# A change to a kernel

A Trainium2 kernel in Tile for eight cores. Each change is traced through the code before it is run; then its result is given, and at the end why.

## The inputs

From the reference program:

~~~python
kernel_name = 'mk_seq_preln_d1_jaxref_r8_9670b2'
~~~

The reference program's inputs, by name, type and shape, before any split over the cores:

~~~text
L0_attn_x: bfloat16 [16, 256, 128]
L0_attn_Wq: bfloat16 [128, 128]
L0_attn_Wk: bfloat16 [128, 128]
L0_attn_Wv: bfloat16 [128, 128]
L0_attn_Wo: bfloat16 [128, 128]
L0_ffn_Wqkv: bfloat16 [6, 128, 3072]
L0_ffn_q_scale: bfloat16 [6, 64]
L0_ffn_k_scale: bfloat16 [6, 64]
L0_ffn_Wo: bfloat16 [6, 1024, 128]
L0_ffn_ln_g: bfloat16 [6, 128]
L0_ffn_ln_b: bfloat16 [6, 128]
L0_ffn_W1: bfloat16 [6, 128, 682]
L0_ffn_b1: bfloat16 [6, 682]
L0_ffn_W2: bfloat16 [6, 341, 128]
L0_ffn_b2: bfloat16 [6, 128]
~~~

## The kernel

This version passes the check below.

~~~python
import contextlib
import math
import ml_dtypes
import numpy as np
from concourse import bass, mybir
from concourse.alu_op_type import AluOpType as Alu
F32 = mybir.dt.float32
BF = mybir.dt.bfloat16
Act = mybir.ActivationFunctionType
AX = mybir.AxisListType
DEPTH = 6
NEG = -1.0e30
def input_shard_spec():
    return {"L0_attn_x": (("core_a", "core_b", "hbm"), None, None)}
def _consts():
    cols = {}
    parts = []
    def add(name, arr):
        a = np.zeros((128, arr.shape[1]), np.float32)
        a[: arr.shape[0]] = arr
        o = sum(p.shape[1] for p in parts)
        cols[name] = (o, arr.shape[1])
        parts.append(a)
    add("ident", np.eye(128))
    add("ones", np.full((128, 128), 1.0 / 128))
    add("center", np.eye(128) - 1.0 / 128)
    p = np.arange(128)
    add("tri", np.where(p[None, :] > p[:, None], NEG, 0))
    E4 = np.zeros((128, 2, 32))
    for which in range(2):
        for half in range(2):
            E4[half * 64:(half + 1) * 64, which, 2 * half + which] = 1
    add("E", E4.reshape(128, 64))
    pm = np.zeros((128, 128))
    pm[p, p ^ 32] = 1
    add("perm", pm)
    m = np.zeros((128, 2, 4, 2, 32), np.float32)
    a = p % 32
    b = np.arange(32)
    m[:, :, :, 0, :] = np.where(b[None, :] < a[:, None], NEG, 0)[:, None, None]
    m[:, :, :, 1, :] = np.where(b[None, :] > a[:, None], NEG, 0)[:, None, None]
    m[:32, 0, :, 0, :] = NEG
    add("lmask", m.reshape(128, 512))
    return np.concatenate(parts, 1).astype(ml_dtypes.bfloat16), cols
def _rope():
    half = np.arange(0, 64, 2, dtype=np.float64)
    inv = 1.0 / 10000.0 ** (half / 64)
    t = np.arange(256, dtype=np.float64)
    fr = t[:, None] * inv[None, :]
    base = (half + 0.4 * 64) / (1.4 * 64)
    power = (t - 128) / 16
    sc = base[None, :] ** power[:, None]
    cos, sin = np.cos(fr), np.sin(fr)
    out = np.zeros((128, 4, 256), np.float32)
    for which in range(2):
        s = sc if which == 0 else 1.0 / sc
        C = np.concatenate([cos * s, cos * s], 1).T
        S = np.concatenate([sin * s, -sin * s], 1).T
        out[:64, 2 * which] = C
        out[64:, 2 * which] = C
        out[:64, 2 * which + 1] = S
        out[64:, 2 * which + 1] = S
    kb = np.full((128, 1), 0.5 * math.log(LNS), np.float32)
    for c in range(4):
        kb[[32 * c, 32 * c + 2]] += math.log(8.0)
    cap = np.full((128, 1), 1e12, np.float32)
    for c in range(4):
        cap[[32 * c, 32 * c + 2]] *= 8.0
    tiny = np.full((128, 1), LNS * 1e-33, np.float32)
    return np.concatenate([out.reshape(128, 1024), kb, cap, tiny], 1).astype(np.float32)
def kernel(tc, ins, outs):
    with contextlib.ExitStack() as es:
        _Kernel(tc, ins, outs, es).run()
CH = [(0, 128), (128, 256), (341, 469), (469, 597), (256, 341), (597, 682)]
LNS = 65536.0
class _Kernel:
    def __init__(self, tc, ins, outs, es):
        self.tc, self.nc, self.ins, self.out = tc, tc.nc, ins, outs[0]
        self.cst = es.enter_context(tc.sbuf_pool(name="cst", bufs=1))
        self.wp = es.enter_context(tc.sbuf_pool(name="wp", bufs=2))
        self.dr = es.enter_context(tc.tile_pool(name="dr", bufs=2, space=bass.MemoryType.DRAM))
        self.ps = es.enter_context(tc.psum_pool(name="ps", bufs=3))
        self.wk = es.enter_context(tc.sbuf_pool(name="wk", bufs=2))
        self.W = {}
        self.cur = 0
        self.last_tab = None
        self.at = [(-1, 0), (-1, 0)]
        self.ready = 0
    def bank(self, tag, name, dt=F32):
        bufs = BANKS[tag]
        return self.ps.tile([128, 512 if dt == F32 else 1024], dt, name="%s_%d" % (name, self.cur), tag="ps_" + tag, bufs=bufs)
    def tab_op(self, ins):
        if self.last_tab is not None:
            self.tc.add_manual_dep(ins.ins, self.last_tab.ins.name, mybir.DependencyInfo(
                mybir.DependencyClass.NoSync, mybir.DependencyReason.DATA), reason="table order")
        self.last_tab = ins
        return ins
    def act(self, *a, **k):
        return self.tab_op(self.nc.scalar.activation(*a, **k))
    def C(self, name, rows=128):
        o, n = self.cc[name]
        return self.cb[:rows, o:o + n]
    def eng(self, e):
        return {"v": self.nc.vector, "p": self.nc.gpsimd, "s": self.nc.scalar}[e]
    def copy(self, e, dst, src):
        if e == "s":
            self.nc.scalar.copy(dst, src)
        else:
            self.eng(e).tensor_copy(dst, src)
    def queue(self, e):
        return {"y": self.nc.sync, "p": self.nc.gpsimd, "s": self.nc.scalar}[e]
    def pc(self, i, l):
        return self.pcol[:, i, l:l + 1]
    def setup(self):
        nc, ins, cst = self.nc, self.ins, self.cst
        cb_np, self.cc = _consts()
        cdram = nc.inline_tensor(cb_np, name="cbf")
        rdram = nc.inline_tensor(_rope(), name="rope")
        self.tab_op(nc.scalar.preload_act_table_set("natural_log_exp_and_others"))
        self.xrow = cst.tile([128, 2, 2, 128], BF, name="xrow")
        self.cb = cst.tile([128, cb_np.shape[1]], BF, name="cb")
        self.w0 = cst.tile([128, 4, 128], BF, name="w0")
        nc.sync.dma_start(self.xrow[:, 0], ins["L0_attn_x"][0, :, :].rearrange("(p i) d -> p i d", i=2))
        nc.scalar.dma_start(self.cb[:, 0:512], cdram[:, 0:512])
        for i, n in enumerate(["Wq", "Wk", "Wv", "Wo"]):
            (nc.sync if i % 2 else nc.scalar).dma_start(self.w0[:, i, :], ins["L0_attn_" + n][:, :])
        nc.sync.dma_start(self.xrow[:, 1], ins["L0_attn_x"][1, :, :].rearrange("(p i) d -> p i d", i=2))
        nc.sync.dma_start(self.cb[:, 512:], cdram[:, 512:])
        prow = cst.tile([6, 64 + 64 + 128 + 128 + 682 + 128], BF, name="prow")
        off = 0
        poff = {}
        for key, src, n in (("qs", "L0_ffn_q_scale", 64), ("ks", "L0_ffn_k_scale", 64), ("g", "L0_ffn_ln_g", 128),
                            ("b", "L0_ffn_ln_b", 128), ("b1", "L0_ffn_b1", 682), ("b2", "L0_ffn_b2", 128)):
            poff[key] = off
            nc.gpsimd.dma_start(prow[:, off:off + n], ins[src][:, :])
            off += n
        self.prow, self.poff = prow, poff
        rope = cst.tile([128, 1027], F32, name="rope")
        self.rope = rope[:, 0:1024].rearrange("p (a b c) -> p a b c", a=2, b=2)
        self.kb = rope[:, 1024:1027]
        self.load_layer(0)
        nc.sync.dma_start(rope[:], rdram[:, :])
        self.load_layer(1)
        self.epsb = cst.tile([128, 1], F32, name="epsb")
        nc.vector.memset(self.epsb[:], 1e-5)
        self.xs = {}
        for b in range(2):
            for k in range(2):
                t = cst.tile([128, 256], BF, name="xs%d%d" % (b, k))
                nc.vector.memset(t[64:128, 0:1], 0.0)
                self.xs[b, k] = t
        self.x1 = [cst.tile([128, 256], F32, name="x1_%d" % b) for b in range(2)]
        self.sres = [cst.tile([128, 256], F32, name="sres%d" % b) for b in range(2)]
        self.mine = [cst.tile([128, 256], BF, name="mine%d" % b) for b in range(2)]
        self.w0T = cst.tile([128, 4, 128], BF, name="w0T")
        self.w0p = cst.tile([128, 2, 16, 32], BF, name="w0p")
        nc.vector.memset(self.w0p[:], 0.0)
    def params(self):
        nc = self.nc
        pst = self.bank("s", "pst")
        self.pcol = self.cst.tile([128, 11, 6], F32, name="pcol")
        self.lnb = self.cst.tile([128, 6], BF, name="lnb")
        specs = [(i, h, k, 0, 64) for i, k in enumerate(("qs", "ks")) for h in (0, 64)]
        specs += [(2, 0, "g", 0, 128), (3, 0, "b", 0, 128), (4, 0, "b2", 0, 128)]
        specs += [(5 + i, 0, "b1", a, b) for i, (a, b) in enumerate(CH)]
        for i, o, k, a, b in specs:
            nc.tensor.matmul(pst[o:o + b - a, i * 6:i * 6 + 6], self.prow[:, self.poff[k] + a:self.poff[k] + b],
                             self.ident[:6, :6], start=True, stop=True)
        nc.vector.tensor_copy(self.pcol[:, 0:9, :], pst[:, 0:54].rearrange("p (a b) -> p a b", b=6))
        nc.vector.tensor_copy(self.pcol[:85, 9:11, :], pst[:85, 54:66].rearrange("p (a b) -> p a b", b=6))
        nc.vector.tensor_copy(self.lnb[:], self.pcol[:, 3, :])
    def load_layer(self, l):
        if l >= DEPTH:
            return
        nc, wp, ins = self.nc, self.wp, self.ins
        q = self.queue(PLACE["wq"] if l > 1 else "y")
        w = {}
        w["qkv"] = wp.tile([128, 3072], BF, name="qkv")
        q.dma_start(w["qkv"][:], ins["L0_ffn_Wqkv"][l, :, :])
        w["o"] = wp.tile([128, 8, 128], BF, name="wo")
        src = ins["L0_ffn_Wo"][l, :, :].rearrange("(g j d) n -> j d g n", g=4, j=4)
        for j in range(4):
            half, k = j // 2, j % 2
            q.dma_start(w["o"][half * 64:half * 64 + 64, k * 4:k * 4 + 4, :], src[j])
        w["1"] = wp.tile([128, 682], BF, name="w1")
        q.dma_start(w["1"][:], ins["L0_ffn_W1"][l, :, :])
        w["2"] = wp.tile([128, 3, 128], BF, name="w2")
        q.dma_start(w["2"][:, 0:2, :], ins["L0_ffn_W2"][l, 0:256, :].rearrange("(c p) n -> p c n", p=128))
        q.dma_start(w["2"][:85, 2, :], ins["L0_ffn_W2"][l, 256:341, :])
        self.W[l] = w
    def prep_layer(self, l, eng):
        if l >= DEPTH:
            return
        self.ready = l + 1
        nc, wp, w = self.nc, self.wp, self.W[l]
        w["tab"] = wp.tile([128, 2, 2, 256], BF, name="tab", bufs=2)
        for i in (1, 0):
            eng.tensor_scalar(w["tab"][:, i], self.rope[:, i], self.pc(i, l), None, Alu.mult)
        w["1g"] = wp.tile([128, 682], BF, name="w1g", bufs=2)
        eng.tensor_scalar(w["1g"][:], w["1"][:], self.pc(2, l), None, Alu.mult)
        pb = self.bank("s", "pb")
        for i, (a, b) in enumerate(CH):
            nc.tensor.matmul(pb[:b - a, i:i + 1], w["1"][:, a:b], self.lnb[:, l:l + 1], start=True, stop=True)
        w["bias"] = wp.tile([128, 6], F32, name="bias")
        nc.vector.tensor_tensor(w["bias"][:, 0:4], pb[:, 0:4], self.pcol[:, 5:9, l], Alu.add)
        nc.vector.tensor_tensor(w["bias"][:85, 4:6], pb[:85, 4:6], self.pcol[:85, 9:11, l], Alu.add)
    def ahead(self):
        n = len(self.W)
        if n < DEPTH and min(self.at) >= (n - 2, len(STEPS) - 1) and self.at[0] >= (n - 1, AHEAD[0]):
            self.load_layer(n)
        n = self.ready
        if 2 <= n < len(self.W) and self.at[0] >= (n - 1, AHEAD[1]):
            self.prep_layer(n, self.eng(PLACE["prep"][2]))
    def layernorm(self, b, src_b, src_sub, out_dt):
        nc, wk = self.nc, self.wk
        pm = self.bank(TAG["pm"], "pm")
        if out_dt == BF:
            nc.tensor.matmul(pm[:, 0:256], self.center, src_b, start=True, stop=True)
            xc = pm[:, 0:256]
        else:
            nc.tensor.matmul(pm[:, 0:256], self.ones, src_b, start=True, stop=True)
            xc = wk.tile([128, 256], out_dt, name="xc%d" % b, bufs=1)
            nc.vector.tensor_tensor(xc[:], src_sub, pm[:, 0:256], Alu.subtract)
        sq = wk.tile([128, 256], BF, name="lnsq%d" % b)
        if out_dt == BF or PLACE["lnsq"][0] == "s":
            nc.scalar.activation(sq[:], xc[:], Act.Square)
        else:
            nc.vector.tensor_tensor(sq[:], xc[:], xc[:], Alu.mult)
        nc.tensor.matmul(pm[:, 256:512], self.ones, sq[:], start=True, stop=True)
        ve = wk.tile([128, 256], F32, name="ve%d" % b, bufs=1)
        self.act(ve[:], pm[:, 256:512], Act.Ln, bias=self.epsb[:])
        rs = wk.tile([128, 256], out_dt, name="rs%s%d" % ("f" if out_dt == F32 else "b", b), bufs=1)
        self.act(rs[:], ve[:], Act.Exp, scale=-0.5)
        return xc, rs
    def shift(self, b, k):
        nc, xs, s = self.nc, self.xs[b, k], self.sres[b]
        self.copy(PLACE["shift"][2 * k], xs[0:64, :], s[0:64, :])
        self.copy(PLACE["shift"][2 * k + 1], xs[64:128, 1:256], s[64:128, 0:255])
        return xs
    def w0_prep(self):
        nc = self.nc
        pw = self.bank("s", "pw", BF)
        for i in range(4):
            nc.tensor.transpose(pw[:, i * 128:(i + 1) * 128], self.w0[:, i, :], self.ident)
        nc.vector.tensor_copy(self.w0T[:], pw[:, 0:512].rearrange("p (a b) -> p a b", a=4))
        nc.vector.tensor_copy(self.w0p[:, :, :, 0:8], self.w0T[:, 0:2, :].rearrange("p a (h d) -> p a h d", d=8))
    def first(self, b):
        nc, wk, ident = self.nc, self.wk, self.ident
        pxt = self.bank("s", "pxt", BF)
        for i in range(2):
            nc.tensor.transpose(pxt[:, i * 128:(i + 1) * 128], self.xrow[:, b, i, :], ident)
        x0 = wk.tile([128, 256], F32, name="x0_%d" % b, bufs=1)
        xb0 = wk.tile([128, 256], BF, name="xb0_%d" % b, bufs=1)
        pv_ = pxt[:, 0:256].rearrange("p (i q) -> p q i", i=2)
        nc.vector.tensor_copy(xb0[:].rearrange("p (q i) -> p q i", i=2), pv_)
        nc.scalar.copy(x0[:].rearrange("p (q i) -> p q i", i=2), pv_)
        yield 1.0
        xc, rs = self.layernorm(b, xb0[:], x0[:], BF)
        xn = wk.tile([128, 256], BF, name="xn0_%d" % b, bufs=1)
        nc.vector.tensor_tensor(xn[:], xc[:], rs[:], Alu.mult)
        yield 1.5
        if b == 0:
            self.w0_prep()
        qkT = wk.tile([128, 2, 4, 256], BF, name="qkT%d" % b, bufs=1, tag="kt%d" % b)
        for g2 in range(2):
            for which in range(2):
                pq = self.bank(TAG["pq"], "pq")
                for k in range(2):
                    g = g2 * 2 + k
                    nc.tensor.matmul(pq[:, k * 256:(k + 1) * 256],
                                     self.w0p[:, which, 4 * g:4 * g + 4, :].rearrange("p a b -> p (a b)"), xn[:],
                                     start=True, stop=True)
                dst = qkT[:, which, 2 * g2:2 * g2 + 2, :].rearrange("p a b -> p (a b)")
                f = 1.0 if which else 1.0 / math.sqrt(8.0)
                if PLACE["qk0"][2 * g2 + which] == "s":
                    nc.scalar.activation(dst, pq[:], Act.Copy, scale=f)
                else:
                    nc.vector.tensor_scalar(dst, pq[:], f, None, Alu.mult)
            yield L0["proj"]
        v9 = wk.tile([128, 2, 16, 9], BF, name="v9_%d" % b, bufs=1)
        nc.gpsimd.memset(v9[:], 1.0)
        pvv = self.bank(TAG["pvv"], "pvv")
        for t in range(2):
            nc.tensor.matmul(pvv[:, t * 128:(t + 1) * 128], xn[:, t * 128:(t + 1) * 128], self.w0T[:, 2, :],
                             start=True, stop=True)
        nc.vector.tensor_copy(v9[:, :, :, 0:8], pvv[:, 0:256].rearrange("p (t h d) -> p t h d", t=2, d=8))
        yield 0.5
        po = self.bank("o", "po0")
        nmx = wk.tile([128, 16, 3], F32, name="nmx%d" % b, bufs=1)
        nm1 = wk.tile([128, 16], F32, name="nm1_%d" % b, bufs=1)
        S, P = {}, {}
        def scores(h):
            s = S[h] = self.bank(TAG["s0"][h % 4], "s0")
            g, j = h // 4, h % 4
            r = slice(32 * j, 32 * j + 8)
            tri2 = self.C("tri").unsqueeze(1).to_broadcast([128, 2, 128])
            nc.tensor.matmul(s[:, 0:512].rearrange("p (a b) -> p a b", b=256)[:, :, 0:128], self.ident, tri2, start=True,
                             stop=False, skip_group_check=True)
            nc.tensor.matmul(s[:, 0:128], qkT[r, 0, g, 0:128], qkT[r, 1, g, 0:128], start=False, stop=False,
                             skip_group_check=True)
            nc.tensor.matmul(s[:, 128:384], qkT[r, 0, g, 128:256], qkT[r, 1, g, 0:256], start=False, stop=True,
                             skip_group_check=True)
            nc.vector.tensor_reduce(nmx[:, h, :], s[:, 0:384].rearrange("p (a b) -> p a b", a=3), AX.X, Alu.max,
                                    negate=True)
            self.eng(PLACE["nm1"][h]).tensor_tensor(nm1[:, h:h + 1], nmx[:, h, 1:2], nmx[:, h, 2:3], Alu.min)
        def soft(h):
            if h % 2 == 0:
                P[h // 2] = wk.tile([128, 1024], BF, name="P0_%d" % b, tag="P%d" % b)[:, 0:768].rearrange("p (a b) -> p a b", a=2)
            p = P[h // 2]
            s = S.pop(h)
            self.act(p[:, h % 2, 0:128], s[:, 0:128], Act.Exp, bias=nmx[:, h, 0:1])
            self.act(p[:, h % 2, 128:384], s[:, 128:384], Act.Exp, bias=nm1[:, h:h + 1])
        def pv(hp):
            p = P.pop(hp)
            ptp = self.bank("s", "ptp", BF)
            for i in range(6):
                nc.tensor.transpose(ptp[:, i * 128:(i + 1) * 128], p[:, i // 3, (i % 3) * 128:(i % 3 + 1) * 128],
                                    ident)
            pt = wk.tile([128, 1280], BF, name="pt0_%d" % b, tag="PT%d" % b)[:, 0:768].rearrange("p (a b) -> p a b", a=2)
            dst = pt.rearrange("p a b -> p (a b)")
            self.copy(PLACE["pt0"][hp], dst, ptp[:, 0:768])
            for k in range(2):
                h = 2 * hp + k
                o0 = po[:, h * 9:h * 9 + 9]
                o1 = po[:, 144 + h * 9:144 + h * 9 + 9]
                nc.tensor.matmul(o0, pt[:, k, 0:128], v9[:, 0, h, :], start=True, stop=True)
                nc.tensor.matmul(o1, pt[:, k, 128:256], v9[:, 0, h, :], start=True, stop=False)
                nc.tensor.matmul(o1, pt[:, k, 256:384], v9[:, 1, h, :], start=False, stop=True)
        d1, d2 = L0["lag"]
        for h in range(16 + d2):
            if h < 16:
                scores(h)
            if d1 <= h < 16 + d1:
                soft(h - d1)
            if h >= d2 and (h - d2) % 2 == 0 and h - d2 < 16:
                pv((h - d2) // 2)
            yield L0["head"]
        aT = wk.tile([128, 256], BF, name="aT%d" % b, bufs=1)
        pat = self.bank("s", "pat", BF)
        rd = wk.tile([128, 2, 16], F32, name="rd0_%d" % b, bufs=1)
        pov = po[:, 0:288].rearrange("p (t h d) -> p t h d", t=2, d=9)
        nc.vector.reciprocal(rd[:], pov[:, :, :, 8])
        ar = wk.tile([128, 2, 16, 8], BF, name="ar0_%d" % b, bufs=1)
        for t in range(2):
            nc.vector.tensor_tensor(ar[:, t], pov[:, t, :, 0:8], rd[:, t].unsqueeze(2).to_broadcast([128, 16, 8]),
                                    Alu.mult)
            nc.tensor.transpose(pat[:, t * 128:(t + 1) * 128], ar[:, t].rearrange("p h d -> p (h d)"), ident)
        nc.vector.tensor_copy(aT[:], pat[:, 0:256])
        yield 1.0
        py0 = self.bank("s", "py0")
        nc.tensor.matmul(py0[:, 0:256], self.w0T[:, 3, :], aT[:], start=True, stop=True)
        x1 = self.x1[b]
        nc.vector.tensor_tensor(x1[:], x0[:], py0[:, 0:256], Alu.add)
        nc.vector.tensor_copy(xb0[:], x1[:])
        yield 1.0
        xc, rs = self.layernorm(b, xb0[:], x1[:], F32)
        nc.vector.tensor_tensor(self.sres[b][:], xc[:], rs[:], Alu.mult)
        yield 1.0
    def layer(self, b, l):
        nc, wk, ident, w = self.nc, self.wk, self.ident, self.W[l]
        qkv, tab = w["qkv"], w["tab"]
        xs = self.shift(b, 0)
        yield 0.5
        kt = wk.tile([128, 8, 256], BF, name="kt%d" % b, bufs=1, tag="kt%d" % b)
        qt = wk.tile([128, 8, 256], BF, name="qt%d" % b, bufs=1)
        raws, sqs, rbs = {}, {}, {}
        def raw(which, c2):
            gp = c2 // 2
            if gp not in sqs:
                sqs[gp] = wk.tile([128, 2, 4, 256], BF, name="sq%d" % b, bufs=1)
            p = self.bank(TAG["pA"], "pA")
            for k in range(2):
                base = 1024 * which + (2 * c2 + k) * 128
                nc.tensor.matmul(p[:, k * 256:(k + 1) * 256], qkv[:, base:base + 128], xs[:], start=True, stop=True)
            a = raws[which, c2] = wk.tile([128, 2, 256], BF, name="a%d" % b, bufs=8)
            self.copy(PLACE["a"][2 * c2 + which], a[:].rearrange("p a b -> p (a b)"), p[:])
            sq = sqs[gp][:, which, 2 * (c2 % 2):2 * (c2 % 2) + 2, :]
            e = PLACE["sq"][2 * c2 + which]
            if e == "s":
                nc.scalar.activation(sq.rearrange("p a b -> p (a b)"), p[:], Act.Square)
            else:
                self.eng(e).tensor_tensor(sq, a[:], a[:], Alu.mult)
        def rr(gp):
            sq = sqs.pop(gp)
            pss = self.bank(TAG["pss"], "pss")
            for which in range(2):
                for c4 in range(4):
                    nc.tensor.matmul(pss[32 * c4:32 * c4 + 32, 0:256], self.C("E")[:, which * 32:which * 32 + 32],
                                     sq[:, which, c4, :], start=(which == 0), stop=(which == 1), skip_group_check=True)
            ln = wk.tile([128, 256], F32, name="lnss%d" % b)
            self.act(ln[:], pss[:, 0:256], Act.Ln, scale=LNS, bias=self.kb[:, 2:3])
            r = wk.tile([128, 256], BF, name="r%d" % b)
            self.act(r[:], ln[:], Act.Exp, scale=-0.5, bias=self.kb[:, 0:1])
            nc.vector.tensor_scalar(r[:], r[:], self.kb[:, 1:2], None, Alu.min)
            rd = self.dr.tile([128, 256], BF, name="rd%d" % b)
            self.queue(PLACE["rq"][0]).dma_start(rd[:], r[:])
            rb = rbs[gp] = wk.tile([128, 4, 2, 256], BF, name="rb%d" % b, bufs=2)
            rv = rd[:].rearrange("(c x w) t -> x c (w t)", x=16, w=2)
            for hh in range(2):
                self.queue(PLACE["rq"][1 + hh]).dma_start(rb[64 * hh:64 * hh + 64].rearrange("p c w t -> p c (w t)"),
                                  rv[hh].unsqueeze(0).to_broadcast([64, 4, 512]))
        def rot(which, c2):
            a = raws.pop((which, c2))
            o = 2 * (c2 % 2)
            rb = rbs[c2 // 2][:, o:o + 2, which, :]
            mode = PLACE["rot"][2 * c2 + which]
            if mode != "o":
                ar = wk.tile([128, 2, 256], BF, name="ar%d" % b, bufs=2)
                self.eng(mode).tensor_tensor(ar[:], a[:], rb, Alu.mult)
                a = ar
            u = wk.tile([128, 2, 2, 256], BF, name="u%d" % b, bufs=3)
            self.eng(PLACE["u"][2 * c2 + which]).tensor_tensor(u[:], a[:].unsqueeze(1).to_broadcast([128, 2, 2, 256]),
                                    tab[:, which].unsqueeze(2).to_broadcast([128, 2, 2, 256]), Alu.mult)
            p = self.bank(TAG["pR"], "pR")
            nc.tensor.matmul(p[:], ident, u[:, 0].rearrange("p a b -> p (a b)"), start=True, stop=False)
            nc.tensor.matmul(p[:], self.C("perm"), u[:, 1].rearrange("p a b -> p (a b)"), start=False, stop=True)
            dst = (qt if which == 0 else kt)[:, 2 * c2:2 * c2 + 2, :]
            if mode != "o":
                nc.scalar.copy(dst.rearrange("p a b -> p (a b)"), p[:])
            else:
                nc.vector.tensor_tensor(dst, rb, p[:].rearrange("p (a b) -> p a b", a=2), Alu.mult)
        v4 = wk.tile([128, 8, 256], BF, name="v4_%d" % b, bufs=1)
        wv = qkv[:, 2048:3072].rearrange("p (g j d) -> p j g d", g=4, j=4)
        def values(w2):
            pv = self.bank(TAG["pv4"], "pv4")
            for wi in range(2):
                for j in range(4):
                    wd = 2 * w2 + wi
                    nc.tensor.matmul(pv[32 * j:32 * j + 32, wi * 256:wi * 256 + 256],
                                     xs[:, 32 * wd:32 * wd + 32], wv[:, j], start=True, stop=True)
            self.copy(PLACE["v4"][w2], v4[:, 2 * w2:2 * w2 + 2, :].rearrange("p a b -> p (a b)"), pv[:])
        Ps, Pns, PTs, Ss = {}, {}, {}, {}
        def s1(gp, half):
            pS = self.bank("s", "pS")
            nc.tensor.matmul(pS[:], ident, self.C("lmask"), start=True, stop=False, skip_group_check=True)
            hp = slice(64 * half, 64 * half + 64)
            for wd in range(8):
                t, gq = wd // 4, wd % 4
                for c4 in range(4):
                    c = 4 * gp + c4
                    col = (t * 4 + c4) * 64
                    o = slice(32 * gq, 32 * gq + 32)
                    lo = 32 if wd == 0 else 0
                    nc.tensor.matmul(pS[o, col + lo:col + 64], qt[hp, c, 32 * wd:32 * wd + 32],
                                     kt[hp, c, 32 * wd - 32 + lo:32 * wd + 32], start=False, stop=False,
                                     skip_group_check=True)
            nm = wk.tile([128, 8], BF, name="nm%d" % b)
            nc.vector.tensor_reduce(nm[:], pS[:].rearrange("p (a b) -> p a b", b=64), AX.X, Alu.max, negate=True)
            Ss[gp, half] = pS, nm
        def s2(gp, half):
            pS, nm = Ss.pop((gp, half))
            if half == 0:
                Ps[gp] = wk.tile([128, 1024], BF, name="P%d" % b, tag="P%d" % b)[:].rearrange("p (x a h b) -> p x a h b", x=2, a=8, h=2)
            P = Ps[gp]
            nc.tensor.matmul(pS[:], ident, nm[:].unsqueeze(2).to_broadcast([128, 8, 64]), start=False, stop=True,
                             skip_group_check=True)
            self.act(P[:, :, :, half, :].rearrange("p x a b -> p a x b"),
                     pS[:].rearrange("p (a x b) -> p a x b", a=8, x=2), Act.Exp)
        def norm(gp, half):
            eng = self.eng(PLACE["pn"][2 * gp + half])
            P = Ps[gp]
            if half == 0:
                Pns[gp] = wk.tile([128, 2, 8, 2, 32], BF, name="Pn%d" % b)
            den = wk.tile([128, 8], F32, name="den%d" % b)
            if PLACE["den"][2 * gp + half] == "v":
                nc.vector.tensor_reduce(den[:], P[:, :, :, half, :].rearrange("p x a b -> p a x b"), AX.XY, Alu.add)
            else:
                pp = wk.tile([128, 8, 32], F32, name="pp%d" % b)
                nc.gpsimd.tensor_tensor(pp[:], P[:, 0, :, half, :], P[:, 1, :, half, :], Alu.add)
                nc.vector.tensor_reduce(den[:], pp[:], AX.X, Alu.add)
            rden = wk.tile([128, 8], F32, name="rden%d" % b)
            nc.vector.reciprocal(rden[:], den[:])
            eng.tensor_tensor(Pns[gp][:, :, :, half, :].rearrange("p x a b -> p a x b"),
                              P[:, :, :, half, :].rearrange("p x a b -> p a x b"),
                              rden[:].unsqueeze(2).unsqueeze(3).to_broadcast([128, 8, 2, 32]), Alu.mult)
        def trans(gp):
            Pn = Pns.pop(gp)
            pT = self.bank("s", "pT", BF)
            PT = wk.tile([128, 1280], BF, name="PT%d" % b, tag="PT%d" % b)
            for x_ in range(2):
                for t in range(2):
                    for gh in range(2):
                        a = (t * 2 + gh) * 2
                        o = gh * 512 + (1 - x_) * 256 + t * 128
                        nc.tensor.transpose(pT[:, o:o + 128], Pn[:, x_, a:a + 2, :, :].rearrange("p a h b -> p (a h b)"),
                                            ident)
            for k in range(2):
                self.copy(PLACE["pt"][2 * gp + k], PT[:, 512 * k:512 * k + 512], pT[:, 512 * k:512 * k + 512]) if PLACE["pt"][2 * gp] != PLACE["pt"][2 * gp + 1] else None
            if PLACE["pt"][2 * gp] == PLACE["pt"][2 * gp + 1]:
                self.copy(PLACE["pt"][2 * gp], PT[:, 0:1024], pT[:])
            PTs[gp] = PT
        OT = wk.tile([128, 2, 4, 256], BF, name="OT%d" % b, bufs=1)
        def pvs(gp):
            PT = PTs.pop(gp)
            pO = [self.bank("o", "pO%d" % k) for k in range(2)]
            for gh in range(2):
                g = 2 * gp + gh
                for wd in range(8):
                    for j in range(4):
                        r = slice(32 * j, 32 * j + 32)
                        st = v4[r, wd, g * 64:g * 64 + 64]
                        po = pO[j % 2][64 * (j // 2):64 * (j // 2) + 64, gh * 256:(gh + 1) * 256]
                        base = gh * 512 + 32 * wd
                        if wd == 7:
                            mv = PT[r, base:base + 32]
                            o_ = po[:, 32 * wd:32 * wd + 32]
                        else:
                            mv = PT[r, base:base + 576].rearrange("p (a k) -> p a k", k=288)[:, :, 0:32]
                            o_ = po[:, 32 * wd:32 * wd + 64].rearrange("p (a k) -> p a k", a=2)
                        nc.tensor.matmul(o_, st, mv, start=(wd == 0 and gh == 0), stop=(wd == 7),
                                         skip_group_check=True)
            for k in range(2):
                self.copy(PLACE["ot"][2 * gp + k], OT[:, k, 2 * gp:2 * gp + 2, :].rearrange("p a b -> p (a b)"), pO[k][:])
        sres = self.sres[b]
        def proj():
            py = self.bank(TAG["py"], "py")
            for i in range(4):
                nc.tensor.matmul(py[:, 0:256], w["o"][:, (i // 2) * 4 + i % 2, :], OT[:, i // 2, i % 2, :], start=(i == 0), stop=False)
            for i in range(4):
                nc.tensor.matmul(py[:, 0:256], w["o"][:, (i // 2) * 4 + 2 + i % 2, :], OT[:, i // 2, 2 + i % 2, :], start=False, stop=(i == 3))
            nc.vector.tensor_tensor(sres[:], sres[:], py[:, 0:256], Alu.add)
        box = {}
        def ln():
            x2 = self.shift(b, 1)
            xc, rs = self.layernorm(b, x2[:], x2[:], BF)
            xn = wk.tile([128, 256], BF, name="xn%d" % b, bufs=1)
            nc.vector.tensor_tensor(xn[:], xc[:], rs[:], Alu.mult)
            box["xn"] = xn
        def ffn1():
            xn = box["xn"]
            hid = wk.tile([128, 3, 256], BF, name="hid%d" % b, bufs=1)
            pags, ges = [], []
            for i, (ia, ig) in enumerate(((0, 2), (1, 3), (4, 5))):
                (a0, a1), (g0, g1) = CH[ia], CH[ig]
                n = a1 - a0
                pag = self.bank(TAG["pag"], "pag")
                nc.tensor.matmul(pag[:n, 256:512], w["1g"][:, g0:g1], xn[:], start=True, stop=True)
                nc.tensor.matmul(pag[:n, 0:256], w["1g"][:, a0:a1], xn[:], start=True, stop=True)
                ge = wk.tile([128, 256], BF, name="ge%d" % b, bufs=3)
                self.act(ge[:n], pag[:n, 256:512], Act.Gelu, bias=w["bias"][:n, ig:ig + 1])
                nc.vector.scalar_tensor_tensor(hid[:n, i, :], pag[:n, 0:256], w["bias"][:n, ia:ia + 1], ge[:n], Alu.add,
                                               Alu.mult)
            self.tab_op(nc.scalar.preload_act_table_set("natural_log_exp_and_others"))
            box["hid"] = hid
        def ffn2():
            hid = box["hid"]
            pf = self.bank(TAG["pf"], "pf")
            for i, n in enumerate((128, 128, 85)):
                nc.tensor.matmul(pf[:, 0:256], w["2"][:n, i, :], hid[:n, i, :], start=(i == 0), stop=(i == 2))
            nc.vector.scalar_tensor_tensor(sres[:], pf[:, 0:256], self.pc(4, l), sres[:], Alu.add, Alu.add)
        do = {"raw": raw, "rr": rr, "val": values, "rot": rot, "s1": s1, "s2": s2, "norm": norm, "trans": trans, "pvs": pvs,
              "proj": proj, "ln": ln, "ffn1": ffn1, "ffn2": ffn2}
        for i, (name, *args, cost) in enumerate(STEPS):
            do[name](*args)
            self.at[b] = (l, i)
            self.ahead()
            yield cost
    def last(self, b):
        nc, wk = self.nc, self.wk
        fin = wk.tile([128, 2, 128], BF, name="fin%d" % b, bufs=1)
        tv = lambda t: t[:].rearrange("p (q i) -> p i q", i=2)
        nc.vector.tensor_tensor(fin[:], tv(self.x1[b]), tv(self.sres[b]), Alu.add)
        pfin = self.bank("s", "pfin", BF)
        for i in range(2):
            nc.tensor.transpose(pfin[:, i * 128:(i + 1) * 128], fin[:, i, :], self.ident)
        nc.vector.tensor_copy(self.mine[b][:], pfin[:, 0:256])
        self.gather(b)
        yield 1.0
    def stream(self, b):
        yield from self.first(b)
        for l in range(DEPTH):
            yield from self.layer(b, l)
        yield from self.last(b)
    def run(self):
        nc, tc = self.nc, self.tc
        self.setup()
        self.ident, self.ones, self.center = self.C("ident"), self.C("ones"), self.C("center")
        def extra(g):
            first = True
            n = 0
            for c in g:
                yield c
                n += 1
                if n == L0["prep"][0]:
                    self.params()
                if n == L0["prep"][1]:
                    self.prep_layer(0, self.eng(PLACE["prep"][0]))
                if n == L0["prep"][2]:
                    self.prep_layer(1, self.eng(PLACE["prep"][1]))
        streams = [extra(self.stream(0)), self.stream(1)]
        t = [0.0, OFFSET]
        while streams[0] is not None or streams[1] is not None:
            b = min((i for i in range(2) if streams[i] is not None), key=lambda i: t[i])
            try:
                self.cur = b
                t[b] += next(streams[b])
            except StopIteration:
                streams[b] = None
    def gather(self, b):
        nc, tc = self.nc, self.tc
        every = self.cst.tile([128, 8, 256], BF, name="every%d" % b)
        with tc.collective(replica_groups=[list(range(8))], shared_outs=[every[:]], sems=1) as col:
            (recv,) = col.sems
            col.remote_dma_broadcast_einops(every[:], self.mine[b][:], remote_sem=recv, repeat="R p f -> S p R f")
            col.wait_inc(recv, 16, acquire=[every[:]])
        nc.sync.dma_start(self.out[:, :, :].rearrange("(r s) (p i) d -> s p r (i d)", s=2, i=2)[b], every[:])
OFFSET = 8.0
L0 = {"proj": 1.0, "head": 1.0, "lag": (2, 4), "prep": (14, 14, 14)}
AHEAD = [12, 20]
TAG = {"pm": "u", "pq": "u", "pvv": "u", "pA": "u", "pss": "u", "pR": "u", "pv4": "u", "py": "u", "pag": "u", "pf": "u",
       "s0": "uuuu"}
BANKS = {"u": 3, "s": 2, "o": 2, "w": 1}
PLACE = {"shift": "vvvv", "a": "ssssssss", "sq": "svsvsvsv", "u": "vvvvvvpp", "v4": "ssss", "pt": "vvvv", "ot": "ssss",
         "rq": "yyy", "wq": "y", "pn": "pppv",
         "rot": "oooooooo", "qk0": "svsv", "nm1": "v" * 16, "pt0": "vvsvvsvv", "prep": "vpp", "lnsq": "ss", "den": "vvvv"}
STEPS = [
    ("raw", 1, 0, 1.2), ("raw", 0, 0, 1.2), ("raw", 1, 1, 1.2), ("raw", 0, 1, 1.2), ("rr", 0, 0.0),
    ("raw", 1, 2, 1.2), ("raw", 0, 2, 1.2), ("raw", 1, 3, 1.2), ("raw", 0, 3, 1.2), ("rr", 1, 0.0),
    ("val", 0, 0.8), ("val", 1, 0.8), ("rot", 1, 0, 1.2), ("rot", 0, 0, 1.2), ("rot", 1, 1, 1.2), ("rot", 0, 1, 1.2),
    ("s1", 0, 0, 0.0), ("rot", 1, 2, 1.2), ("s1", 0, 1, 0.0), ("s2", 0, 0, 0.0), ("rot", 0, 2, 1.2), ("s2", 0, 1, 0.0),
    ("norm", 0, 0, 0.0), ("rot", 1, 3, 1.2), ("norm", 0, 1, 0.0), ("rot", 0, 3, 1.2), ("trans", 0, 0.8),
    ("s1", 1, 0, 0.0), ("s1", 1, 1, 0.0), ("val", 2, 1.0), ("s2", 1, 0, 0.0), ("val", 3, 1.0), ("s2", 1, 1, 0.0),
    ("norm", 1, 0, 1.0), ("pvs", 0, 1.0), ("norm", 1, 1, 1.0), ("trans", 1, 1.0), ("pvs", 1, 1.0),
    ("proj", 1.0), ("ln", 1.0), ("ffn1", 1.5), ("ffn2", 1.0),
]
~~~

## The check

Each version is built for the chip and then run in the instruction-level simulator with its race detector on. The run must end, and the outputs must be finite and agree with the reference within bounds. A version can fail by a data race, a semaphore race, a deadlock, NaN or inf, wrong values, a read of memory that it has not written, or a refusal by the build. The simulator fills memory that was never written with NaN and refuses most reads of bytes that still belong to an earlier tile. Tile gives a tile its slot at its first write; tiles of one tag take their slots in the order in which the code first writes them, while other ready work may be reordered; a deadlock over slots is found when the kernel is built. The race detector takes semaphore waits and drains, with what follows from them, as order. Queue order serves between TensorE's matmuls and transposes, except in the row-tile case below; on another engine it does not order a compute instruction's write after an earlier compute instruction's read, whatever the distance. It also counts as data races, when nothing orders them, two engines on one PSUM bank and 32-partition quadrant, reads included; two matmuls from different row tiles of one tiling mode into one bank and quadrant; and two Pool instructions in which different Q7 cores both read or both write the same 16 partitions, the cores being counted from each operand's start partition. A wait on an engine's compute instruction covers its earlier compute instructions. Most reads of SBUF or PSUM bytes last written under another tensor's name are refused, padding included.

## Change 1, to the kernel above

~~~diff
--- before.py
+++ after.py
@@ -289,20 +289,23 @@
         nmx = wk.tile([128, 16, 3], F32, name="nmx%d" % b, bufs=1)
         nm1 = wk.tile([128, 16], F32, name="nm1_%d" % b, bufs=1)
         S, P = {}, {}
-        def scores(h):
-            s = S[h] = self.bank(TAG["s0"][h % 4], "s0")
-            g, j = h // 4, h % 4
-            r = slice(32 * j, 32 * j + 8)
+        def scores(h0):
             tri2 = self.C("tri").unsqueeze(1).to_broadcast([128, 2, 128])
-            nc.tensor.matmul(s[:, 0:512].rearrange("p (a b) -> p a b", b=256)[:, :, 0:128], self.ident, tri2, start=True,
-                             stop=False, skip_group_check=True)
-            nc.tensor.matmul(s[:, 0:128], qkT[r, 0, g, 0:128], qkT[r, 1, g, 0:128], start=False, stop=False,
-                             skip_group_check=True)
-            nc.tensor.matmul(s[:, 128:384], qkT[r, 0, g, 128:256], qkT[r, 1, g, 0:256], start=False, stop=True,
-                             skip_group_check=True)
-            nc.vector.tensor_reduce(nmx[:, h, :], s[:, 0:384].rearrange("p (a b) -> p a b", a=3), AX.X, Alu.max,
-                                    negate=True)
-            self.eng(PLACE["nm1"][h]).tensor_tensor(nm1[:, h:h + 1], nmx[:, h, 1:2], nmx[:, h, 2:3], Alu.min)
+            hs = (h0, h0 + 1)
+            for h in hs:
+                s = S[h] = self.bank(TAG["s0"][h % 4], "s0")
+                nc.tensor.matmul(s[:, 0:512].rearrange("p (a b) -> p a b", b=256)[:, :, 0:128], self.ident, tri2, start=True,
+                                 stop=False, skip_group_check=True)
+            for lo, hi, q in ((0, 128, 0), (128, 384, 128)):
+                for h in hs:
+                    g, j = h // 4, h % 4
+                    r = slice(32 * j, 32 * j + 8)
+                    nc.tensor.matmul(S[h][:, lo:hi], qkT[r, 0, g, q:q + 128], qkT[r, 1, g, 0:hi - lo], start=False,
+                                     stop=(lo > 0), skip_group_check=True)
+            for h in hs:
+                nc.vector.tensor_reduce(nmx[:, h, :], S[h][:, 0:384].rearrange("p (a b) -> p a b", a=3), AX.X, Alu.max,
+                                        negate=True)
+                self.eng(PLACE["nm1"][h]).tensor_tensor(nm1[:, h:h + 1], nmx[:, h, 1:2], nmx[:, h, 2:3], Alu.min)
         def soft(h):
             if h % 2 == 0:
                 P[h // 2] = wk.tile([128, 1024], BF, name="P0_%d" % b, tag="P%d" % b)[:, 0:768].rearrange("p (a b) -> p a b", a=2)
@@ -328,7 +331,7 @@
                 nc.tensor.matmul(o1, pt[:, k, 256:384], v9[:, 1, h, :], start=False, stop=True)
         d1, d2 = L0["lag"]
         for h in range(16 + d2):
-            if h < 16:
+            if h < 16 and h % 2 == 0:
                 scores(h)
             if d1 <= h < 16 + d1:
                 soft(h - d1)
@@ -604,22 +607,44 @@
             col.remote_dma_broadcast_einops(every[:], self.mine[b][:], remote_sem=recv, repeat="R p f -> S p R f")
             col.wait_inc(recv, 16, acquire=[every[:]])
         nc.sync.dma_start(self.out[:, :, :].rearrange("(r s) (p i) d -> s p r (i d)", s=2, i=2)[b], every[:])
-OFFSET = 8.0
-L0 = {"proj": 1.0, "head": 1.0, "lag": (2, 4), "prep": (14, 14, 14)}
-AHEAD = [12, 20]
-TAG = {"pm": "u", "pq": "u", "pvv": "u", "pA": "u", "pss": "u", "pR": "u", "pv4": "u", "py": "u", "pag": "u", "pf": "u",
-       "s0": "uuuu"}
-BANKS = {"u": 3, "s": 2, "o": 2, "w": 1}
-PLACE = {"shift": "vvvv", "a": "ssssssss", "sq": "svsvsvsv", "u": "vvvvvvpp", "v4": "ssss", "pt": "vvvv", "ot": "ssss",
-         "rq": "yyy", "wq": "y", "pn": "pppv",
-         "rot": "oooooooo", "qk0": "svsv", "nm1": "v" * 16, "pt0": "vvsvvsvv", "prep": "vpp", "lnsq": "ss", "den": "vvvv"}
-STEPS = [
-    ("raw", 1, 0, 1.2), ("raw", 0, 0, 1.2), ("raw", 1, 1, 1.2), ("raw", 0, 1, 1.2), ("rr", 0, 0.0),
-    ("raw", 1, 2, 1.2), ("raw", 0, 2, 1.2), ("raw", 1, 3, 1.2), ("raw", 0, 3, 1.2), ("rr", 1, 0.0),
-    ("val", 0, 0.8), ("val", 1, 0.8), ("rot", 1, 0, 1.2), ("rot", 0, 0, 1.2), ("rot", 1, 1, 1.2), ("rot", 0, 1, 1.2),
-    ("s1", 0, 0, 0.0), ("rot", 1, 2, 1.2), ("s1", 0, 1, 0.0), ("s2", 0, 0, 0.0), ("rot", 0, 2, 1.2), ("s2", 0, 1, 0.0),
-    ("norm", 0, 0, 0.0), ("rot", 1, 3, 1.2), ("norm", 0, 1, 0.0), ("rot", 0, 3, 1.2), ("trans", 0, 0.8),
-    ("s1", 1, 0, 0.0), ("s1", 1, 1, 0.0), ("val", 2, 1.0), ("s2", 1, 0, 0.0), ("val", 3, 1.0), ("s2", 1, 1, 0.0),
-    ("norm", 1, 0, 1.0), ("pvs", 0, 1.0), ("norm", 1, 1, 1.0), ("trans", 1, 1.0), ("pvs", 1, 1.0),
-    ("proj", 1.0), ("ln", 1.0), ("ffn1", 1.5), ("ffn2", 1.0),
-]
+OFFSET = 15.0
+L0 = {'proj': 1.0, 'head': 0.7, 'lag': [1, 5], 's': 'u', 'prep': [14, 16, 22]}
+AHEAD = [2, 20]
+TAG = {'pA': 'u',
+ 'pR': 'u',
+ 'pag': 'u',
+ 'pf': 'u',
+ 'pm': 'u',
+ 'pq': 'u',
+ 'pss': 'u',
+ 'pv4': 'u',
+ 'pvv': 'u',
+ 'py': 'u',
+ 's0': 'uuuw'}
+BANKS = {'u': 3, 's': 2, 'o': 2, 'w': 1}
+PLACE = {'a': 'sssssvss',
+ 'den': 'vvvv',
+ 'lnsq': 'vs',
+ 'nm1': 'vvvvvvvvvvvvvvvv',
+ 'ot': 'sssv',
+ 'pn': 'pppv',
+ 'prep': 'vpp',
+ 'pt': 'ssvs',
+ 'pt0': 'vvvvvvvs',
+ 'qk0': 'svsv',
+ 'rot': 'oooooopo',
+ 'rq': 'ypy',
+ 'shift': 'vsvs',
+ 'sq': 'vpsvsvsv',
+ 'u': 'vpvvvvpp',
+ 'v4': 'vsss',
+ 'wq': 'y'}
+STEPS = [('raw', 1, 1, 1.2), ('raw', 1, 0, 1.2), ('raw', 0, 0, 1.2), ('raw', 0, 1, 1.2), ('rr', 0, 0.0),
+ ('raw', 1, 2, 1.2), ('raw', 0, 2, 1.2), ('raw', 1, 3, 0.7), ('val', 0, 1.3), ('raw', 0, 3, 1.2),
+ ('rr', 1, 0.0), ('rot', 1, 1, 1.2), ('rot', 1, 0, 1.2), ('rot', 0, 0, 1.2), ('val', 1, 0.8),
+ ('rot', 0, 1, 1.2), ('s1', 0, 0, 0.0), ('rot', 1, 2, 1.2), ('rot', 0, 2, 0.7), ('s1', 0, 1, 0.0),
+ ('rot', 1, 3, 1.2), ('s2', 0, 0, 0.0), ('s2', 0, 1, 0.0), ('norm', 0, 0, 0.0), ('rot', 0, 3, 1.2),
+ ('norm', 0, 1, 0.0), ('s1', 1, 1, 0.0), ('s1', 1, 0, 0.0), ('s2', 1, 0, 0.0), ('val', 3, 1.0),
+ ('val', 2, 1.0), ('trans', 0, 0.8), ('s2', 1, 1, 0.0), ('norm', 1, 0, 2.0), ('pvs', 0, 1.0),
+ ('norm', 1, 1, 1.0), ('trans', 1, 1.0), ('pvs', 1, 1.0), ('proj', 1.0), ('ln', 1.0), ('ffn1', 1.5),
+ ('ffn2', 1.0)]
~~~

### Trace

**Step 1. The hunks.**
- `scores` now takes a pair (h0, h0+1). It touches PSUM tags "u" and "w", `qkT`, `nmx`, `nm1`.
- The head loop calls it on even h only.
- `OFFSET` becomes 15, `head` 0.7, `lag` [1, 5], `prep` [14, 16, 22], `AHEAD` [2, 20]. `'s'` in `L0` has no printed reader.
- `TAG["s0"]` is 'uuuw', so h%4 == 3 uses the single "w" bank. `PLACE` moves several operations between engines. `STEPS` is reordered.

**Step 2. Pair matmuls.** For h0=2 the tiles are S[2] in "u" and S[3] in "w". Each first gets `start=True` with the mask on columns 0:128 and 256:384. Then come columns 0:128 for both heads, then 128:384. Slices: lo=0 gives `q=0`, keys 0:128; lo=128 gives queries 128:256, keys 0:256. These match the removed lines. Does interleaving break an accumulation group? The Trainium skill's PSUM page says `first_mm` clears bits over one bank, and the two heads are in different banks. Columns 128:256 have clear bits, so they are overwritten; 256:384 accumulate. Row tiles 32j and 32(j+1) go to different banks, so within a pair no bank receives two 32-row tiles.

**Step 3. Head loop.** h=0: scores 0, 1. h=1: soft(0). h=2: scores 2, 3, then soft(1). h=5: soft(4), pv(0). h=16: soft(15). h=19: pv(7); h=20 ends. Every soft finds its S, and every pv follows both softs.

**Step 4. Banks.** Banks total 3+2+2+1 = 8. At h=4, heads 4 and 5 take "u" while 3 holds "w". At h=6, head 6 joins head 5 in "u", and head 7 takes "w", released by soft(3) at h=4. At most two "u" tiles stay open across a yield, and the third serves the other stream's `pA`, `pss` or `pm`, each closed in its own step.

**Step 5. Inverted P slots.** Tag "P%d" has two slots. At h=5, soft(4) first writes P[2] before pv(0) is traced, yet needs P[0] released by pv(0)'s transposes. Is this a cycle? The transposes need only P[0], already written by soft(0) and soft(1), and an "s" slot for `ptp`. The copy after them is not a `tab_op`. Other ready work may be reordered, so they can go ahead of soft(4). A cycle would need both "s" slots held by tiles whose release is a later `tab_op`, such as `pS`. That depends on timing.

**Step 6. Stream times.** `first` runs heads from t=5.0 to 19.7; layer 0 starts at 22.7. Within a layer: s1(0,0) at 16.5, s1(0,1) at 18.4, s2(0,·) at 19.6, s1(1,1), s1(1,0) and s2(1,0) at 20.8, s2(1,1) at 23.6, end 34.1. Stream 0 first opens `pS` at 39.2. Stream 1's heads run from 20.0 to 34.7. They do not meet, and the heads of stream 0 end before those of stream 1 start. During heads the remaining "s" users (`pst`, `pb`, `pxt`, `pw`, `pat`, `py0`) close in their own step without a later table operation. The inversion resolves.

**Step 7. Last-in order of s1/s2.** `('s1', 1, 1)`, `('s1', 1, 0)`, `('s2', 1, 0)` leaves (1,1) open. If the other stream held one `pS` then, (1,0) would lack a slot and table order would close a cycle. The streams stay 15.0 apart with period 34.1. When stream 0 is at 20.8, stream 1 is at 5.8; when stream 1 is at 20.8, stream 0 is at 1.7 of the next layer. Open windows are 16.5–19.6 and 20.8–23.6, so neither overlaps. `trans` 0 at 22.8 takes the slot that s2(1,0) freed.

**Step 8. Prefetch.** Step index 20 is `rot` 1 3, when both gp 0 `pS` tiles are open, and `ahead` then traces `pb` in "s". s2(0,0) does not depend on `pb`; it fires and frees a slot for it. Load of layer 2 waits for `min(self.at) >= (0, 41)`, at t=70.8; prep follows at 75.2, before stream 0 uses layer 2 at 90.9. Later layers repeat this. `params` (after yield 14) precedes `prep_layer(0)` (16) and `prep_layer(1)` (22).

**Step 9. Step order.** All four raws of a group precede its `rr`. rot (1,1), (1,0), (0,0), (0,1) precede s1(0,0); the other four precede s1(1,1). s2 half 0 comes first in each group, so `Ps[gp]` exists. All four `val` precede `pvs` 0. `trans` follows both norms.

**Step 10. Engine moves.**
- `sq[1]`, `u[1]` and rot 'p' on Pool read and write SBUF only, from partition 0.
- Does `rot` mode 'p' change the math? `rb` is constant over each 64-row half, and `perm` pairs p with p^32 inside a half, so the scale commutes. `nc.scalar.copy` then writes `qt`.
- `pt` gp 1 is 'v','s': two engines read one bank of `pT`. Tile serialises a same-bank pair of two engines within a tensor.
- `rq[1]` 'p' is a plain bf16 DMA from the DRAM tile; both halves of `rb` are still written.
- `shift` on ScalarE keeps partitions 64:128, and column 0 keeps its memset.
- `lnsq` 'v' multiplies an SBUF tile by itself.

**Step 11. Space.** The new `ar%d` adds 1024 B × 2 × 2 = 4096 B. A sum gives about 29.7 KB constants, 27.5 KB weights and 148.7 KB work, near 206,000 B. The Trainium skill's SBUF page leaves about 208 KiB, 212,992 B, usable. Roughly 6.9 KiB remains.

**Step 12. Weighing.** No race, illegal operand or unwritten read was found. The riskiest new access is the first write of P[2] in soft(4) before pv(0). It is closed by the transposes in `pv` needing only P[0] and an "s" slot, with `OFFSET = 15.0` keeping `pS` tiles out of the heads. A slot deadlock in the build is the residual risk; the forecast is a pass.

Verdict before the run: it passes the check (chance of passing: 82 in 100).

### Result

The version passed the check.

## Why change 1 passed

A near version deadlocked:

~~~text
concourse.bass_interp.DeadlockException: Deadlock detected!
Tile pm_1_289 (needed by I-290, InstMatmult from kernel.py::218) is waiting for a slot of tag 'ps_u' of pool 'ps' (bufs=3); all of that tag's slots are held by s0_0_237, s0_0_259, s0_0_261.
Tile qkv_2153 (needed by I-2154, InstDMACopy from kernel.py::179) is waiting for a slot of tag 'qkv' (without tag= or offset=, a tile's tag is its name) of pool 'wp' (bufs=2); all of that tag's slots are held by qkv_128, qkv_141.
[cut]
~~~

From that version to this one:

~~~diff
--- before.py
+++ after.py
@@ -608,21 +608,43 @@
             col.wait_inc(recv, 16, acquire=[every[:]])
         nc.sync.dma_start(self.out[:, :, :].rearrange("(r s) (p i) d -> s p r (i d)", s=2, i=2)[b], every[:])
-OFFSET = 8.0
-L0 = {"proj": 1.0, "head": 1.0, "lag": (2, 4), "prep": (14, 14, 14)}
-AHEAD = [12, 20]
-TAG = {"pm": "u", "pq": "u", "pvv": "u", "pA": "u", "pss": "u", "pR": "u", "pv4": "u", "py": "u", "pag": "u", "pf": "u",
-       "s0": "uuuu"}
-BANKS = {"u": 3, "s": 2, "o": 2, "w": 1}
-PLACE = {"shift": "vvvv", "a": "ssssssss", "sq": "svsvsvsv", "u": "vvvvvvpp", "v4": "ssss", "pt": "vvvv", "ot": "ssss",
-         "rq": "yyy", "wq": "y", "pn": "pppv",
-         "rot": "oooooooo", "qk0": "svsv", "nm1": "v" * 16, "pt0": "vvsvvsvv", "prep": "vpp", "lnsq": "ss", "den": "vvvv"}
-STEPS = [
-    ("raw", 1, 0, 1.2), ("raw", 0, 0, 1.2), ("raw", 1, 1, 1.2), ("raw", 0, 1, 1.2), ("rr", 0, 0.0),
-    ("raw", 1, 2, 1.2), ("raw", 0, 2, 1.2), ("raw", 1, 3, 1.2), ("raw", 0, 3, 1.2), ("rr", 1, 0.0),
-    ("val", 0, 0.8), ("val", 1, 0.8), ("rot", 1, 0, 1.2), ("rot", 0, 0, 1.2), ("rot", 1, 1, 1.2), ("rot", 0, 1, 1.2),
-    ("s1", 0, 0, 0.0), ("rot", 1, 2, 1.2), ("s1", 0, 1, 0.0), ("s2", 0, 0, 0.0), ("rot", 0, 2, 1.2), ("s2", 0, 1, 0.0),
-    ("norm", 0, 0, 0.0), ("rot", 1, 3, 1.2), ("norm", 0, 1, 0.0), ("rot", 0, 3, 1.2), ("trans", 0, 0.8),
-    ("s1", 1, 0, 0.0), ("s1", 1, 1, 0.0), ("val", 2, 1.0), ("s2", 1, 0, 0.0), ("val", 3, 1.0), ("s2", 1, 1, 0.0),
-    ("norm", 1, 0, 1.0), ("pvs", 0, 1.0), ("norm", 1, 1, 1.0), ("trans", 1, 1.0), ("pvs", 1, 1.0),
-    ("proj", 1.0), ("ln", 1.0), ("ffn1", 1.5), ("ffn2", 1.0),
-]
+OFFSET = 15.0
+L0 = {'proj': 1.0, 'head': 0.7, 'lag': [1, 5], 's': 'u', 'prep': [14, 16, 22]}
+AHEAD = [2, 20]
+TAG = {'pA': 'u',
+ 'pR': 'u',
+ 'pag': 'u',
+ 'pf': 'u',
+ 'pm': 'u',
+ 'pq': 'u',
+ 'pss': 'u',
+ 'pv4': 'u',
+ 'pvv': 'u',
+ 'py': 'u',
+ 's0': 'uuuw'}
+BANKS = {'u': 3, 's': 2, 'o': 2, 'w': 1}
+PLACE = {'a': 'sssssvss',
+ 'den': 'vvvv',
+ 'lnsq': 'vs',
+ 'nm1': 'vvvvvvvvvvvvvvvv',
+ 'ot': 'sssv',
+ 'pn': 'pppv',
+ 'prep': 'vpp',
+ 'pt': 'ssvs',
+ 'pt0': 'vvvvvvvs',
+ 'qk0': 'svsv',
+ 'rot': 'oooooopo',
+ 'rq': 'ypy',
+ 'shift': 'vsvs',
+ 'sq': 'vpsvsvsv',
+ 'u': 'vpvvvvpp',
+ 'v4': 'vsss',
+ 'wq': 'y'}
+STEPS = [('raw', 1, 1, 1.2), ('raw', 1, 0, 1.2), ('raw', 0, 0, 1.2), ('raw', 0, 1, 1.2), ('rr', 0, 0.0),
+ ('raw', 1, 2, 1.2), ('raw', 0, 2, 1.2), ('raw', 1, 3, 0.7), ('val', 0, 1.3), ('raw', 0, 3, 1.2),
+ ('rr', 1, 0.0), ('rot', 1, 1, 1.2), ('rot', 1, 0, 1.2), ('rot', 0, 0, 1.2), ('val', 1, 0.8),
+ ('rot', 0, 1, 1.2), ('s1', 0, 0, 0.0), ('rot', 1, 2, 1.2), ('rot', 0, 2, 0.7), ('s1', 0, 1, 0.0),
+ ('rot', 1, 3, 1.2), ('s2', 0, 0, 0.0), ('s2', 0, 1, 0.0), ('norm', 0, 0, 0.0), ('rot', 0, 3, 1.2),
+ ('norm', 0, 1, 0.0), ('s1', 1, 1, 0.0), ('s1', 1, 0, 0.0), ('s2', 1, 0, 0.0), ('val', 3, 1.0),
+ ('val', 2, 1.0), ('trans', 0, 0.8), ('s2', 1, 1, 0.0), ('norm', 1, 0, 2.0), ('pvs', 0, 1.0),
+ ('norm', 1, 1, 1.0), ('trans', 1, 1.0), ('pvs', 1, 1.0), ('proj', 1.0), ('ln', 1.0), ('ffn1', 1.5),
+ ('ffn2', 1.0)]
~~~

The easiest place to break is the "u" PSUM tag, which has three banks and is shared by paired scores and the other stream. The code makes table operations strictly ordered: `tab_op` ties each Ln or Exp to the one traced before it.

The near version has the same paired `scores`, but `"lag": (2, 4)`, `"s0": "uuuu"` and `OFFSET = 8.0`. At time 9 stream 0 runs h=4: it opens heads 4 and 5, and soft(2) closes head 2. Heads 3, 4 and 5 stay open, likely `s0_0_237`, `s0_0_259` and `s0_0_261`. Stream 1 then traces its layernorm. `pm_1_289` needs a "u" slot, its Ln needs `pm`, and soft(3), traced later, must follow that Ln. Only soft(3) can free head 3, so the cycle closes. The message gives the slot holders; the table edge comes from the code. The `qkv_2153` wait probably follows from it.

Here `'lag': [1, 5]` leaves at most two score tiles open at a yield, and `'s0': 'uuuw'` puts every fourth head outside "u". At the h=4 yield soft(3) has closed head 3 and heads 4 and 5 hold two "u" banks, so the third is free. The meeting point moves as well: with `OFFSET = 15.0` and `'head': 0.7`, stream 1's first `pm` is traced at 16.0, after h=15, when the only open score tile is head 15, in "w". By count, either the lag or the tag alone would leave a "u" bank free at the h=4 yield where the near version stuck (not run).

On a chip. No chip run of this version is shown, and a pass in the simulator leaves that open.

The trace in hindsight. The forecast was right. Step 4 decided it: "At most two "u" tiles stay open across a yield", with the third bank for the other stream's `pm`. It did not spell out the table-order cycle behind that need; step 7 applied that reasoning only to `pS`. Step 12 ranked P[2] as the riskiest access, while the near run failed on "u". Recounting confirms heads at 5.0 to 19.7, period 34.1, layer 2's load at 70.8, and about 205,900 B of space. The pass settles for the build the doubts about P[2], the reversed `s1` order and prefetch. Step 5 relied on ready work being reordered, which the check states.

To carry over. When paired allocation meets a shared slot tag and a forced order of table operations, count the tiles open at each yield. Check that the other stream's next table operation can get its slot without one traced later.
